# A change to a kernel

A Trainium2 kernel in raw Bass. Each change is traced through the code before it is run; then its result is given, and at the end why.

## The inputs

From the reference program:

~~~python
kernel_name = 'mk_adaln_ffn_d2_seqx_r8_230b3b'
~~~

The reference program's inputs, by name, type and shape:

~~~text
x: float32 [8, 256, 128]
itok_B_0_2: int32 [8]
itok_B_0_8: int32 [8]
L0_cond_W1: float32 [128, 32]
L0_cond_b1: float32 [32]
L0_cond_v: float32 [32]
L0_ffn_gate_weight: float32 [8, 128]
L0_ffn_w1: float32 [8, 512, 128]
L0_ffn_b1: float32 [8, 512]
L0_ffn_w2: float32 [8, 128, 512]
L0_ffn_b2: float32 [8, 128]
L1_cond_W1: float32 [10, 128, 32]
L1_cond_b1: float32 [10, 32]
L1_cond_W2: float32 [10, 32, 128]
L1_cond_b2: float32 [10, 128]
L1_cond_gamma: float32 [10, 128]
L1_cond_beta: float32 [10, 128]
L1_ffn_gate_w: float32 [128, 8]
L1_ffn_w1: float32 [8, 128, 512]
L1_ffn_b1: float32 [8, 512]
L1_ffn_w2: float32 [8, 512, 128]
L1_ffn_b2: float32 [8, 128]
L1_ffn_gamma: float32 [128]
L1_ffn_beta: float32 [128]
~~~

## The kernel

This version passes the check below. Parts that the changes do not touch are left out, as marked.

~~~python
import numpy as np
import concourse.bass as bass
from concourse import mybir
from contextlib import ExitStack
F32 = mybir.dt.float32
F32R = mybir.dt.float32r
BF16 = mybir.dt.bfloat16
F16 = mybir.dt.float16
I32 = mybir.dt.int32
U32 = mybir.dt.uint32
ACT = mybir.ActivationFunctionType
ALU = mybir.AluOpType
AX = mybir.AxisListType
B, S, D, E, H, A = 8, 256, 128, 8, 512, 32
N = B * S
# ... lines 16 to 21 left out
GA = 3
TA = GA * 4
ZC = 7
TS = 256
NTL = GA * 512 * 2 // TS + E - 1
NZ = (E * GA * 512 + TS) // (128 * ZC)
CAP = GA * 512
WS, XS, HS = 64.0, 16.0, 8.0
# ... lines 30 to 32 left out
AT = {
# ... lines 34 to 39 left out
    "x2": 7.5,
# ... lines 41 to 43 left out
    "x2T": 13.0,
# ... lines 45 to 53 left out
    "copied": 0.3,
# ... lines 55 to 66 left out
    "add": 1.5,
# ... lines 68 to 71 left out
    "bis": 2.95,
    "upd": 0.9,
    "tile": 0.3,
    "tdve": 0.2,
    "yo": 1.3,
# ... lines 77 to 83 stand in the diff
NH = 4
NTMP = 3
# ... lines 86 to 91 stand in the diff
    "rank": 13.55, "e": 13.5, "w": 16.6, "x2T": 12.9, "x2a": 13.2, "cT": 20.5, "scatter": 2.0,
}
LATE = {
    "h": 1.5, "act_h": 1.5, "xa": 3.3, "stats": 3.6, "rstd": 4.4, "s1": 5.5, "s2": 7.0, "stats2": 8.5, "rstd2": 9.4,
    "n2a": 9.8, "n2": 11.2, "nT": 13.5, "xn": 12.9, "hi": 13.1, "lo": 13.6, "lg": 15.3, "d": 14.5, "top": 14.7,
    "rank": 17.2, "e": 16.4, "w": 20.6, "x2T": 16.9, "x2a": 17.2, "cT": 24.5, "scatter": 2.0,
}
PLACE = [LATE, MID, MID, {"s1": 5.5, "s2": 7.5, "n2a": 10.2, "lg": 17.6, "d": 17.2, "top": 17.8, "e": 19.0, "w": 21.5}]
def step_order():
    out = []
    for p in range(2):
        out += [(0, e, g, e) for g in range(GA) for e in (2 * p, 2 * p + 1)]
    out += [(0, e, g, e) for g in range(GA) for e in range(4, 8)]
# ... lines 105 to 112 left out
def build_adaln_ffn(nc, t, out):
    STEPS = step_order()
    NS0 = 32
    US = 4 * NS0
    UD = US + 2 * NTL
    UNITS = [("dense", s, c) for s in range(NS0) for c in range(4)]
    UNITS += [("tile", i, h) for i in range(NTL) for h in range(2)]
    UNITS += [("dense", s, c) for s in range(NS0, NS0 + E) for c in range(4)]
# ... lines 121 to 123 left out
    def unit0(s):
        return 4 * s if s < NS0 else UD + 4 * (s - NS0)
    RES = [("dense", s) for s in range(NS0)] + [("tile", i) for i in range(NTL)] + [("dense", s) for s in range(NS0, NS0 + E)]
    res_of = {x: q for q, x in enumerate(RES)}
    def last_unit(q):
        kind, v = RES[q]
        return unit0(v) + 3 if kind == "dense" else US + 2 * v + 1
    with ExitStack() as ctx:
        def sb(name, shape, dt=F32):
            return ctx.enter_context(nc.sbuf_tensor(name, shape, dt))
        def sem(name):
            return ctx.enter_context(nc.semaphore(name))
        scr = [nc.dram_tensor(f"gates{i}", [NT, E, 128], F32, kind="Internal").ap() for i in range(2)]
        acc = sb("acc", [128, N])
# ... lines 138 to 144 left out
        ident = sb("ident", [128, 128])
        identb = sb("identb", [128, 128], BF16)
        gTb = sb("gTb", [E, N])
# ... lines 148 to 173 left out
        gw1 = sb("gw1", [D, E])
# ... lines 175 to 186 left out
        b1f = [sb(f"b1f{i}", [128, 4 * E]) for i in range(2)]
        b2f = sb("b2f", [E, D])
        b2T = [sb(f"b2T{i}", [D, E]) for i in range(2)]
# ... lines 190 to 200 left out
        scx = nc.dram_tensor("sorted_in", [E * CAP + TS, 2 * D], F16, kind="Internal").ap()
        scy = nc.dram_tensor("sorted_out", [NTL * TS, D], F32, kind="Internal").ap()
# ... lines 203 to 219 left out
        it256 = sb("it256", [128, NTL])
        cmp_ = sb("cmp_", [128, NTL, E])
        cmp2 = sb("cmp2", [128, NTL, E])
        tef = sb("tef", [128, 2, NTL])
        tei = sb("tei", [128, 3, NTL], I32)
        wraw = sb("wraw", [128, 2, 1024])
# ... lines 226 to 232 stand in the diff
        wh = whl[:, 0:E * 512].rearrange("p (e n) -> p e n", e=E)
        wl = whl[:, E * 512:2 * E * 512].rearrange("p (e n) -> p e n", e=E)
        w2 = sb("w2", [128, E, 512])
        w2s = w2[:, :, :].rearrange("p e n -> p (e n)").bitcast(F16).rearrange("p (e n) -> p e n", e=E)
        yg = whl[:, :].bitcast(F32)[:, 0:2 * TA * D].rearrange("p (k d) -> p k d", d=D)
        h32 = sb("h32", [128, NH, 512])
        tmp = sb("tmp", [128, NTMP, 512])
# ... lines 240 to 242 left out
        fgr = sb("fgr", [128, 2 * D])
# ... lines 244 to 249 left out
        x2 = sb("x2", [128, 4 * D])
# ... lines 251 to 260 left out
        iota8 = sb("iota8", [128, 4, E])
# ... lines 262 to 264 left out
        bank = [ctx.enter_context(nc.psum_tensor(f"bank{i}", [128, 512], F32)) for i in range(8)]
        ld = {}
# ... lines 267 to 276 left out
        s_tmp = sem("s_tmp")
        s_tma = sem("s_tma")
        s_acc = sem("s_acc")
# ... lines 280 to 291 left out
        t_z = sem("t_z")
        t_zm = sem("t_zm")
        t_sc = sem("t_sc")
        t_xr = [sem(f"t_xr{i}") for i in range(NX)]
        t_tr = sem("t_tr")
# ... lines 297 to 307 stand in the diff
        s_scr1 = [sem(f"s_scr1_{g}") for g in range(NG)]
        s_gtb = [sem(f"s_gtb{i}") for i in range(GA)]
        s_out = sem("s_out")
        p_at = sem("p_at")
        p_th = sem("p_th")
# ... lines 313 to 347 left out
        m_x2T = sem("m_x2T")
# ... lines 349 to 366 left out
        def at(q, pos, fn):
            Q[q].append((pos, len(Q[q]), fn))
        def spread(q, who, pos, step, parts):
            reached = {}
            for n, part in enumerate(parts):
                def fn(eng, n=n, part=part):
                    if n:
                        eng.wait_ge(chain[who][0], reached["n"])
                    ins = part(eng)
                    if n < len(parts) - 1:
                        chain[who][1] += 1
                        reached["n"] = chain[who][1]
                        ins.then_inc(chain[who][0], 1)
                at(q, pos + step * n, fn)
        def is_split(u):
            kind, v, c = UNITS[u]
            return kind == "tile" or c not in FULL[STEPS[v][0]]
# ... lines 384 to 391 left out
        def act_share(u):
            return SHARE0 if u < US else SHARE if u < UD else SHARE1
# ... lines 394 to 396 left out
        def after(name, g):
            return PLACE[g].get(name, AT.get(name))
        terms = []
        kept = sorted(range(ND), key=lambda s: (STEPS[s][2], s))
        for s in range(NS0 + E):
            if s >= ND:
                terms.append((unit0(s) + 4 + LAG + AT["term"], "y", s))
            else:
                terms.append((4 * ND + AT["kept0"] + KEPT * kept.index(s), "y", s))
# ... lines 406 to 421 stand in the diff
        def layer_of(kind, v):
            return STEPS[v][0] if kind == "y" else 1
        done0 = {g: max(i for i, (_, k, v) in enumerate(terms) if group_of(k, v) == g and layer_of(k, v) == 0) + 1
                 for g in range(NG)}
        done1 = {g: max(i for i, (_, k, v) in enumerate(terms) if group_of(k, v) == g) + 1 for g in range(NG)}
        misc = []
        EX = [-40.0, -39.0, -38.0, -37.0, -36.0, -35.0, -34.0, -33.0]
        PT = [-34.5, -33.5]
        PB = [-36.5, -35.5] + [AT["chains"] + AT["batch"] * (b - 2) for b in range(2, B)]
        PD = [0.1, AT["pt"], AT["pt"] + 0.1, AT["pt"] + 0.2, AT["pl"], AT["pl"] + 0.1]
        for b in range(B):
            misc.append((PB[b], ("po", b), (p_no, b + 1)))
            misc.append((PB[b] + PD[1] if b > 1 else PT[b], ("pt", b), (p_ev, b + 1)))
            misc.append((PB[b] + PD[4] if b > 1 else -32.0 + 0.5 * b, ("pl", b), (p_lc, b + 1)))
        B0 = PB[B - 1] + PD[5] + 0.3
        for r in range(17):
            misc.append((B0 + AT["bis"] + 2 * r, ("bis", r), (b_upd, r + 1)))
        PG = B0 + 37.3
        misc.append((PG, ("gT0", 0), (b_ev, 1)))
        for g in range(NG):
            misc.append((M0[g] + after("h", g), ("h", g), (m_hs, 2 * g + 2)))
            misc.append((M0[g] + after("xa", g), ("xa", g), (m_n1, g + 1)))
            misc.append((M0[g] + after("x2T", g), ("x2T", g), in_tmp(where[("x2", g)])))
            misc.append((M0[g] + after("nT", g), ("nT", g), (m_xn, g + 1)))
            misc.append((M0[g] + after("lg", g), ("lg", g), (m_d, g + 1)))
            misc.append((M0[g] + after("cT", g), ("cT", g), (m_cE, g + 1)))
        RK = [M0[g] + after("rank", g) for g in range(GA)]
        for g in range(GA):
            misc.append((RK[g] + 0.75, ("rk", g), (t_te, 1) if g == GA - 1 else (t_ix, g + 1)))
        def tpos(i):
            return max(US - 0.4 + 0.05 * i, US + 2 * i - 5 + AT["tile"])
# ... lines 453 to 459 stand in the diff
        for pos, key, free in misc:
            i = 0 if held[0][0] <= held[1][0] else 1
            mb[key] = (6 + i, held[i][1])
            held[i] = (pos + HOLD.get(key[0], 0.8), free)
        mpos = {key: pos for pos, key, _ in misc}
        def misc_bank(eng, key):
            i, free = mb[key]
            if free is not None:
                eng.wait_ge(free[0], free[1])
            return bank[i]
        regs = {}
        def tile_number(eng, name, i):
# ... lines 472 to 474 left out
            if (name, i) not in regs:
                k, top = {"pe": (0, (E - 1) * 2048), "act": (1, (E - 1) * 4), "sp": (2, E * CAP)}[name]
                n = min(NR, NTL - i)
# ... lines 478 to 484 left out
        def pe_m1(u):
            kind, v, c = UNITS[u]
            o = bank[u % 4]
            def fn(pe):
                if kind == "tile":
# ... lines 490 to 527 left out
        def result_read(eng, q):
            kind, v = RES[q]
# ... lines 530 to 533 left out
            else:
                eng.wait_ge(*in_tmp(where[("y", v)]))
        def pe_m2(u):
            kind, v, c = UNITS[u]
# ... lines 538 to 584 left out
        def act_gelu(u):
            kind, v, c = UNITS[u]
            def fn(act):
# ... lines 588 to 594 left out
                if kind == "tile":
                    for k in range(2):
                        last = act.activation(h32[:, u % NH, k * TS:k * TS + TS], bank[u % 4][:, k * TS:k * TS + TS],
                                              ACT.Gelu, bias=b1f[1][:, 2 * c + k:2 * c + k + 4 * (E - 1) + 1][:, bass.ds(r, 1)],
                                              scale=1.0 / (WS * XS))
# ... lines 600 to 602 left out
                act.activation(h32[:, u % NH, :], bank[u % 4][:, :],
                               ACT.Gelu if layer else ACT.Gelu_apprx_tanh,
                               bias=b1f[layer][:, e * 4 + c:e * 4 + c + 1],
                               scale=1.0 / (WS * XS) if layer else 1.0 / (WS * XP)).then_inc(s_g, 1)
            return fn
        def hi_part(q, u):
            def fn(eng):
                eng.wait_ge(s_g, u + 1)
                slot_free(eng, u)
                dst = h16[:, slot(u), :]
                if q == "act":
                    eng.activation(dst, h32[:, u % NH, :], ACT.Copy, scale=HS).then_inc(s_hia, 1)
                else:
                    eng.tensor_scalar(dst, h32[:, u % NH, :], HS, None, ALU.mult).then_inc(s_hid, 1)
            return fn
        def lo_part(u):
            def fn(dve):
                if HIA[u]:
                    dve.wait_ge(s_hia, nha[u])
                else:
                    dve.wait_ge(s_hid, nhd[u])
                slot_free(dve, u)
                dve.scalar_tensor_tensor(l16[:, slot(u), :], h32[:, u % NH, :], HS, h16[:, slot(u), :],
                                         ALU.mult, ALU.subtract).then_inc(s_lo, 1)
            return fn
        for u in range(NU):
            at("pe", u, pe_m1(u))
            at("pe", u + LAG + AT["m2"], pe_m2(u))
            at("act", u, act_gelu(u))
            if not SPLIT[u]:
                continue
            if HIA[u]:
                at("act", u + AT["hia"], hi_part("act", u))
            else:
                at("dve", u, hi_part("dve", u))
            at("dve", u + (AT["lo0"] if u < B0 + 33 else AT["lo"]), lo_part(u))
        def keep(s):
            def fn(act):
                act.wait_ge(s_m2, 4 * s + 4)
                act.activation(ysv[:, s, :], bank[4 + s % 2][:, :], ACT.Copy).then_inc(s_ysv, 1)
# ... lines 643 to 645 left out
        def gated(i, v):
            def fn(dve):
                if i >= NTMP:
                    dve.wait_ge(s_acc, i - NTMP + 1)
                o = tmp[:, i % NTMP, :]
                j = gslot[i]
                dve.wait_ge(s_G[j % NGS], 16 * (j // NGS + 1))
                if v < ND:
                    dve.wait_ge(s_ysv, v + 1)
                    src = ysv[:, v, :]
                else:
                    q = res_of[("dense", v)]
                    dve.wait_ge(s_m2, last_unit(q) + 1)
                    src = bank[4 + q % 2][:, :]
                layer, e, _, _ = STEPS[v]
                dve.scalar_tensor_tensor(o, src, b2T[layer][:, e:e + 1], Gs[:, j % NGS, :], ALU.add, ALU.mult)\
                    .then_inc(s_tmp, 1)
            return fn
        def copied(i, kind, v):
# ... lines 665 to 677 stand in the diff
            def fn(eng):
                eng.wait_ge(*in_tmp(i))
                if i:
                    eng.wait_ge(s_acc, i)
                if kind == "x2":
                    eng.wait_ge(m_xa, v + 1)
# ... lines 684 to 695 stand in the diff
        def load_gates(j):
            ti = ys[j]
            s = terms[ti][2]
            layer, e, g, _ = STEPS[s]
            def fn(sp):
                if layer == 0:
                    sp.wait_ge(s_scr, 16)
                else:
                    sp.wait_ge(s_scr1[g], 16)
                if j >= NGS:
                    sp.wait_ge(*in_tmp(ys[j - NGS]))
                src = scr[layer][4 * g:4 * g + 4, e:e + 1, :].rearrange("t e p -> e t p")
                sp.dma_start(Gs[:, j % NGS, :].rearrange("q (t p) -> q t p", t=4),
                             src.to_broadcast([128, 4, 128])).then_inc(s_G[j % NGS], 16)
            return fn
        for j, ti in enumerate(ys):
            s = terms[ti][2]
            pos = terms[ys[j - NGS]][0] + 1.5 if j >= NGS else PG + 2
            if STEPS[s][0] == 1:
                jj = [i for i in ys if STEPS[terms[i][2]][0] == 1].index(ti)
                pos = max(pos, US + 36.2 + 2 * jj if jj < 3 else US + 42.2 + 0.1 * jj)
            at("sp", pos, load_gates(j))
        ORDER16 = [5, 6, 7, 0, 1, 2, 3, 4]
        NL = E
# ... lines 720 to 734 left out
        def load_w(k):
            def fn(sp):
                if k >= 2:
                    raw_read(sp, k - 2)
                src = t["w_0"][:, k, :] if k < NL else t["w_1"][:, ORDER16[k - NL], :]
                sp.dma_start(wraw[:, k % 2, :], src).then_inc(s_raw[k % 2], 16)
            return fn
        def scale_w(k):
            def fn(eng):
                eng.wait_ge(s_raw[k % 2], loaded(k))
                raw = wraw[:, k % 2, :]
                if k == 0:
                    eng.activation(raw, raw, ACT.Copy, scale=WS).then_inc(s_ws, 1)
                else:
                    eng.tensor_scalar(raw, raw, WS, None, ALU.mult).then_inc(s_ws, 1)
# ... lines 750 to 753 left out
        def high_w(k):
            raw = wraw[:, k % 2, :]
            w2r, w2h, _ = w2_parts(k)
            def by_act(act):
                act.wait_ge(s_ws, k + 1)
                act.activation(wh[:, k, :], raw[:, 0:512], ACT.Copy)
                act.activation(w2h, w2r, ACT.Copy).then_inc(s_wh, 1)
# ... lines 761 to 768 left out
            def fn(pool):
                pool.wait_ge(s_wh, k + 1)
                pool.tensor_tensor(wl[:, k, :], raw[:, 0:512], wh[:, k, :], ALU.subtract).then_inc(s_w, 1)
                if NF:
                    pool.tensor_scalar(w2[:, k, 0:NF * 128], raw[:, 512:512 + NF * 128], HS, None, ALU.mult)
                pool.tensor_tensor(w2l, w2r, w2h, ALU.subtract).then_inc(s_wv, 1)
            return fn
        last_kept = max(where[("y", s)] for s in range(ND))
        def w16_high(k):
            e = ORDER16[k - NL]
            def fn(act):
                act.wait_ge(s_raw[k % 2], loaded(k))
                act.wait_ge(*in_tmp(last_kept))
                act.activation(w16[:, e * 2048:e * 2048 + 1024], wraw[:, k % 2, :], ACT.Copy, scale=WS).then_inc(s_w16h, 1)
# ... lines 783 to 785 left out
            def fn(dve):
                dve.wait_ge(s_w16h, k - NL + 1)
                dve.scalar_tensor_tensor(w16[:, e * 2048 + 1024:e * 2048 + 2048], wraw[:, k % 2, :], WS,
                                         w16[:, e * 2048:e * 2048 + 1024], ALU.mult, ALU.subtract).then_inc(s_w16, 1)
            return fn
        for k in range(NL + E):
# ... lines 792 to 795 left out
            else:
                at("act", w_pos(k) + AT["w16h"], w16_high(k))
                at("dve", w_pos(k) + AT["w16l"], w16_low(k))
            if k:
                at("sp", -60.0 + k if k < 2 else w_pos(k - 2) + AT["raw"], load_w(k))
        def load_w2b(e):
            def fn(sp):
                if e == 0:
                    sp.wait_ge(s_m2, US)
                raw = t["w_1"][:, e, 512:1024].rearrange("p (c n) -> p c n", c=4)[:, FULL[1][0]:4:2, :]
                sp.dma_start(w2[:, e, 0:256].rearrange("p (c n) -> p c n", c=2), raw).then_inc(s_w2b[e], 16)
            return fn
        def scale_w2b(e):
            def fn(pool):
                pool.wait_ge(s_w2b[e], 16)
                pool.tensor_scalar(w2[:, e, 0:256], w2[:, e, 0:256], WS * HS, None, ALU.mult).then_inc(s_w2f, 1)
            return fn
        for e in range(E):
            at("sp", US + 8.2 + 2.0 * e, load_w2b(e))
            at("pool", US + 14.2 + 2.0 * e, scale_w2b(e))
        for name in ("c0", "c1", "ids", "xtm", "bitc", "ident", "ty", "sel", "identb", "g0"):
# ... lines 817 to 821 left out
        def load_x(eng, g):
            eng.dma_start(acc[:, g * 512:g * 512 + 512], t["xT"][:, g * 512:g * 512 + 512]).then_inc(ld[f"x{g}"], 16)
# ... lines 824 to 844 left out
        def act_loads(act):
# ... lines 846 to 849 left out
            act.dma_start(ty[:, :], t["ids"][0:B].rearrange("(n a) -> n a", a=1)).then_inc(ld["ty"], 16)
            act.dma_start(ident[:, :], t["ident"]).then_inc(ld["ident"], 16)
            act.dma_start(identb[:, :], t["identb"]).then_inc(ld["identb"], 16)
            act.dma_start(gw0[:, :], t["gw0"]).then_inc(ld["g0"], 16)
            act.dma_start(b1f[0][:, :], t["b1_0"]).then_inc(ld["g0"], 16)
# ... lines 855 to 867 stand in the diff
            sp.dma_start(triu[:, :], t["triu"]).then_inc(ld["sort"], 16)
            sp.dma_start(it256[:, :], t["it256"]).then_inc(ld["sort"], 16)
            sp.dma_start(region[:, :], t["region"]).then_inc(ld["sort"], 16)
        zr = scx.rearrange("(n p c) d -> n p (c d)", p=128, c=ZC)
        def sp_zero(i):
            def fn(sp):
                if i == 0:
                    sp.wait_ge(t_zm, 3)
                sp.dma_start(zr[i, :, :], zer[:, :].bitcast(F16)).then_inc(t_z, 16)
            return fn
        def sp_lang(b):
            def fn(sp):
                if b == 0:
                    sp.wait_ge(m_one, 3)
                r = sp.value_load(lid[0:1, b:b + 1], min_val=0, max_val=LANGS - 1)
                sp.dma_start(cw1[:, b, :], t["cw1"][bass.ds(r, 1), :, :].rearrange("a p c -> p (a c)")).then_inc(ld["lang"], 16)
                sp.dma_start(cb1[:, b:b + 1], t["cb1"][bass.ds(r, 1), :].rearrange("a p -> p a")).then_inc(ld["lang"], 16)
                sp.dma_start(cw2[0:A + 1, b, :], t["cw2"][bass.ds(r, 1), :, :].rearrange("a p c -> p (a c)"))\
                    .then_inc(ld["lang"], 16)
            return fn
        def sp_scales(sp):
            sp.wait_ge(p_no, B)
            for b in range(B):
                r = sp.value_load(lid[0:1, b:b + 1], min_val=0, max_val=LANGS - 1)
                sp.dma_start(gbc[:, b, :], t["gbc"][bass.ds(r, 1), :].to_broadcast([128, 2 * D])).then_inc(ld["lang"], 16)
        def behind(k):
            return w_pos(k - 2) + AT["raw"] + 0.1
# ... lines 895 to 901 left out
        def warm(pe, n):
            for _ in range(n):
                pe.matmul(bank[7][:, 0:128], onesb[:, :], onesb[:, :], start=True, stop=True)
        def pe_prologue(pe):
# ... lines 906 to 908 left out
            for g in range(NG):
                pe.wait_ge(ld[f"x{g}"], 16)
                last = pe.matmul(bank[0][g * A:g * A + A, :], w1c[:, :], acc[:, g * 512:g * 512 + 512], start=True, stop=True)
# ... lines 912 to 915 left out
            for p in range(2):
                last = pe.matmul(bank[4][0:B, 0:S], vz[:, p * B:p * B + B], attn[:, p * S:p * S + S],
# ... lines 918 to 920 left out
            pe.wait_ge(ld["ident"], 16)
            pe.wait_ge(p_row, 1)
            for l in range(2):
                last = pe.transpose(bank[5][:, l * B:l * B + B], rows[:, l * 128:l * 128 + 128], ident[0:B, 0:B])
# ... lines 925 to 944 left out
            def fn(pe):
                o = misc_bank(pe, ("po", b))
                if b == 0:
                    pe.wait_ge(ld["xtm"], 16)
                    pe.wait_ge(p_one, 2)
                pe.wait_ge(p_ex, 2 * b + 2)
                for j in range(2):
                    for l in range(2):
                        last = pe.matmul(o[:, j * 256:j * 256 + D + 1], ET(b)[:, l * S + j * 128:l * S + j * 128 + 128],
                                         xtm[:, 2 * b + l, :], start=(l == 0), stop=(l == 1))
                last.then_inc(p_po, 1)
            return fn
        def trans(b):
            def fn(pe):
                o = misc_bank(pe, ("pt", b))
                pe.wait_ge(p_no, b + 1)
                for j in range(2):
                    last = pe.transpose(o[:, j * 128:j * 128 + 128], ptm[:, b % 2, j * 128:j * 128 + 128], ident[:, :])
                last.then_inc(p_tr, 1)
            return fn
        def logit(b):
            def fn(pe):
                o = misc_bank(pe, ("pl", b))
                if b == 0:
                    pe.wait_ge(ld["g0"], 32)
                pe.wait_ge(p_ev, b + 1)
                for j in range(2):
                    last = pe.matmul(o[:, j * E:j * E + E], pT[:, b % 2, j * 128:j * 128 + 128], gw0[:, :],
                                     start=True, stop=True)
                last.then_inc(p_lg, 1)
            return fn
        def evac(b):
            def fn(act):
                act.wait_ge(p_tr, b + 1)
                if b >= 2:
                    act.wait_ge(p_lg, b - 1)
                    act.wait_ge(p_x, b - 1)
                act.activation(pT[:, b % 2, :], bank[mb[("pt", b)][0]][:, 0:256], ACT.Copy).then_inc(p_ev, 1)
            return fn
        def norm(b):
            def fn(dve):
                def ln(ins):
                    link(dve, "dve", ins)
                pb = bank[mb[("po", b)][0]]
                dve.wait_ge(p_po, b + 1)
                if b >= 2:
                    dve.wait_ge(p_tr, b - 1)
                ln(dve.tensor_tensor(rr[:, b % 2, 0, :], pb[:, D:512:256], maskt[:, b, 512:514], ALU.mult))
                ln(dve.reciprocal(rr[:, b % 2, 1, :], rr[:, b % 2, 0, :]))
                for j in range(2):
                    last = dve.tensor_scalar(ptm[:, b % 2, j * 128:j * 128 + 128], pb[:, j * 256:j * 256 + D],
                                             rr[:, b % 2, 1, j:j + 1], None, ALU.mult)
                last.then_inc(p_no, 1)
            return fn
        def xsplit(b):
            def fn(dve):
                dve.wait_ge(p_ev, b + 1)
                o_h = xh[:, b // 4, (b % 4) * S:(b % 4) * S + S]
                o_l = xl[:, b // 4, (b % 4) * S:(b % 4) * S + S]
                link(dve, "dve", dve.tensor_scalar(o_h, pT[:, b % 2, :], XP, None, ALU.mult))
                dve.scalar_tensor_tensor(o_l, pT[:, b % 2, :], XP, o_h, ALU.mult, ALU.subtract).then_inc(p_x, 1)
            return fn
        def logcopy(b):
            def fn(dve):
                dve.wait_ge(p_lg, b + 1)
                dve.tensor_copy(L32[:, 2 * b * E:2 * b * E + 2 * E], bank[mb[("pl", b)][0]][:, 0:2 * E]).then_inc(p_lc, 1)
# ... lines 1011 to 1021 left out
        def act_prologue(act):
# ... lines 1023 to 1026 left out
            act.activation(attn, bank[0][:, :], ACT.Tanh, bias=b1c[:, :]).then_inc(p_th, 1)
            act.wait_ge(p_col, 1)
        def act_exponent(i):
            def fn(act):
                act.wait_ge(p_pm, i + 1)
                for l in range(2):
                    act.activation(ET(i)[:, l * S:l * S + S], bank[EB[i]][:, l * S:l * S + S], ACT.Exp,
                                   bias=scol[:, l * B + i:l * B + i + 1], scale=-1.0).then_inc(p_ex, 1)
                if i == B - 1:
                    act.wait_ge(ld["g0"], 32)
# ... lines 1037 to 1041 left out
        def dve_prologue(dve):
# ... lines 1043 to 1057 left out
            dve.tensor_copy(rows, bank[4][0:B, 0:S]).then_inc(p_row, 1)
# ... lines 1059 to 1062 left out
            dve.tensor_copy(scol[:, :], bank[5][:, 0:NT]).then_inc(p_col, 1)
# ... lines 1064 to 1073 left out
            def fn(dve):
                def ln(ins):
                    link(dve, "dve", ins)
                if r == 0:
                    dve.wait_ge(ld["bitc"], 16)
                    dve.wait_ge(p_lc, B)
                    dve.tensor_scalar(junk[:, 0, :], L32[:, :], 0.0, None, ALU.is_ge, ALU.add, accum_out=cnt3[:, 0, 0:1])\
                        .then_inc(b_cnt, 1)
                    return
                dve.wait_ge(b_upd, r)
                for i in range(3 if r > 1 else 1):
                    last = dve.tensor_scalar(junk[:, i, :], L2[:, :], cand[:, i:i + 1].bitcast(F32), None, ALU.is_ge,
                                             ALU.add, accum_out=cnt3[:, r % 2, i:i + 1])
                last.then_inc(b_cnt, 1)
            return fn
        def bis_sum(r):
            def fn(pe):
                o = misc_bank(pe, ("bis", r))
                if r == 0:
                    pe.wait_ge(p_one, 1)
                pe.wait_ge(b_cnt, r + 1)
                n = 3 if r > 1 else 1
                pe.matmul(o[:, 0:n], onesb[:, :], cnt3[:, r % 2, 0:n], start=True, stop=True).then_inc(b_sum, 1)
# ... lines 1097 to 1131 left out
        def gates0_T(pe):
            o = misc_bank(pe, ("gT0", 0))
            pe.wait_ge(b_upd, 17)
            pe.transpose(o[:, 0:128], G0[:, :], ident[:, :]).then_inc(b_gt, 1)
        def gates0_ev(act):
            act.wait_ge(b_gt, 1)
            act.activation(gT0[:, :], bank[mb[("gT0", 0)][0]][:, 0:128], ACT.Copy,
                           scale=1.0 / (WS * HS)).then_inc(b_ev, 1)
# ... lines 1140 to 1145 left out
        def mid(g):
            m = M0[g]
            def pe_h(pe):
                o = misc_bank(pe, ("h", g))
                if g == 0:
                    pe.wait_ge(ld["lang"], 16 * 4 * B)
                pe.wait_ge(s_acc, done0[g])
# ... lines 1153 to 1156 left out
            def act_h(act):
                o = bank[mb[("h", g)][0]]
                act.wait_ge(m_h, g + 1)
                if g == 0:
                    act.wait_ge(ld["lang"], 16 * 4 * B)
# ... lines 1162 to 1164 left out
                for i in range(2):
                    b = 2 * g + i
                    act.activation(hTs[0:A, i * S:i * S + S], o[0:A, i * S:i * S + S], ACT.Relu,
                                   bias=cb1[:, b:b + 1]).then_inc(m_hs, 1)
# ... lines 1169 to 1195 left out
                def fn(pool):
                    pool.wait_ge(ready, g + 1)
                    link(pool, "pool", pool.tensor_scalar(rs[:, k, :], mv[:, k, :, 1], EPS, None, ALU.add))
                    pool.tensor_tensor(rs[:, k, :], rs[:, k, :], mhalf[:, :], ALU.pow).then_inc(done, 1)
                return fn
            def dve_s1(dve):
                o = bank[mb[("xa", g)][0]]
                dve.wait_ge(m_mv, g + 1)
                if g == 0:
                    dve.wait_ge(ld["lang"], 16 * 4 * B)
# ... lines 1206 to 1211 left out
            def dve_s2(dve):
                dve.wait_ge(m_n1, g + 1)
                dve.wait_ge(m_rs, g + 1)
                if g:
                    dve.wait_ge(m_x2T, g)
# ... lines 1217 to 1246 left out
            def act_rows(act):
                act.wait_ge(m_n2, g + 1)
                act.activation(rows_of(0), n2f[:, :].rearrange("p (t d) -> p t d", t=4), ACT.Copy).then_inc(m_xh, 1)
# ... lines 1250 to 1253 left out
            def pe_x2T(pe):
# ... lines 1255 to 1258 left out
                last.then_inc(m_x2T, 1)
# ... lines 1260 to 1265 left out
            def act_xn(act):
# ... lines 1267 to 1270 left out
                act.activation(xn32[:, :], o[:, :], ACT.Copy, scale=1.0 / XS).then_inc(m_xn, 1)
# ... lines 1272 to 1275 left out
            def pe_lg(pe):
                o = misc_bank(pe, ("lg", g))
                if g == 0:
                    pe.wait_ge(ld["gw1"], 16)
# ... lines 1280 to 1293 left out
            def choice():
# ... lines 1295 to 1298 left out
                def _(dve):
                    dve.wait_ge(m_d, g + 1)
                    if g == 0:
                        dve.wait_ge(ld["iota8"], 16)
# ... lines 1303 to 1340 left out
            def weights():
# ... lines 1342 to 1366 left out
                def _(dve):
                    dve.tensor_tensor(cw[:, :, :], oh[:, 0, :, :], oh[:, 1, :, :], ALU.add).then_inc(m_cw, 1)
                return parts
            def pe_cT(pe):
                o = misc_bank(pe, ("cT", g))
                pe.wait_ge(m_cw, g + 1)
                pe.transpose(o[0:32, 0:128], cw[:, :, :].rearrange("p t e -> p (t e)"), ident[:, :]).then_inc(m_cT, 1)
            def act_cE(act):
# ... lines 1375 to 1377 left out
                act.activation(cwT[:, :], bank[mb[("cT", g)][0]][0:32, 0:128], ACT.Copy,
                               scale=1.0 if g < GA else 1.0 / (WS * HS)).then_inc(m_cE, 1)
# ... lines 1380 to 1382 left out
            def sp_gtb(sp):
                sp.wait_ge(s_scr1[g], 16)
                sp.dma_start(gTb[:, g * 512:g * 512 + 512].rearrange("e (t p) -> e t p", p=128),
                             scr[1][4 * g:4 * g + 4, :, :].rearrange("t e p -> e t p")).then_inc(s_gtb[g], 16)
# ... lines 1387 to 1417 left out
        def pe_rank(g):
            def fn(pe):
                o = misc_bank(pe, ("rk", g))
                pe.wait_ge(m_oh, g + 1)
                pe.wait_ge(ld["sort"], 48)
                sl = slice(4 * g, 4 * g + 4)
                pe.matmul(o[:, 0:4 * E], triu[:, :], OB[:, sl, :].rearrange("p t e -> p (t e)"), start=True, stop=False)
                last = pe.matmul(o[:, 0:4 * E], onesb[:, :], cumb[:, sl, :].rearrange("p t e -> p (t e)"),
                                 start=False, stop=True)
                if g == GA - 1:
                    last = pe.matmul(o[:, 4 * E:5 * E], onesb[:, :], cumb[:, TA, :], start=True, stop=True)
                last.then_inc(t_rk, 1)
            return fn
        def rank(g):
            sl = slice(4 * g, 4 * g + 4)
            def add_region(dve):
                dve.wait_ge(t_rk, g + 1)
                if g == 0:
                    dve.wait_ge(ld["sort"], 48)
# ... lines 1437 to 1452 left out
        def _(dve):
            dve.wait_ge(t_zm, 3)
            dve.wait_ge(t_rk, GA)
# ... lines 1456 to 1463 left out
        def _(dve):
            dve.tensor_scalar(e8[:, 2, :], e8[:, 0, :], -1.0, float(CAP), ALU.mult, ALU.add)
            return dve.tensor_tensor_scan(e8[:, 1, :], e8[:, 0, :], zer[:, 0:E], 0.0, ALU.add, ALU.add)
        @tiles
        def _(dve):
            return dve.tensor_tensor(cmp_[:, :, :], e8[:, 1:2, :].to_broadcast([128, NTL, E]),
                                     it256[:, :].unsqueeze(2).to_broadcast([128, NTL, E]), ALU.is_le)
        @tiles
        def _(dve):
            dve.tensor_reduce(tef[:, 0, :], cmp_[:, :, :], AX.X, ALU.add)
            return dve.tensor_tensor(cmp2[:, :, :], cmp_[:, :, :], e8[:, 2:3, :].to_broadcast([128, NTL, E]), ALU.mult)
        @tiles
        def _(dve):
            return dve.tensor_reduce(tef[:, 1, :], cmp2[:, :, :], AX.X, ALU.add)
        @tiles
        def _(dve):
            dve.tensor_scalar(tei[:, 0, :], tef[:, 0, :], float(E - 1), 2048.0, ALU.min, ALU.mult)
            dve.tensor_scalar(tei[:, 1, :], tef[:, 0, :], float(E - 1), 4.0, ALU.min, ALU.mult)
            return dve.tensor_tensor(tef[:, 1, :], tef[:, 1, :], it256[:, :], ALU.add)
# ... lines 1483 to 1486 left out
        def places(fn):
            place_parts.append(fn)
# ... lines 1489 to 1501 left out
        def _(dve):
            return dve.tensor_reduce(pk2[:, :, :], OH[:, :, :, :], AX.X, ALU.add)
        @places
        def _(dve):
            return dve.tensor_tensor(pk2[:, :, :], pk2[:, :, :], pk[:, :, :], ALU.add)
# ... lines 1507 to 1510 left out
            def fn(pool):
                if i == 4 * g and k == 0:
                    pool.wait_ge(t_ix, g + 1)
                    pool.wait_ge(m_xs, g + 1)
                    if g == 0:
                        pool.wait_ge(t_z, 16 * NZ)
                pool.indirect_dma_start(scx, bass.IndirectOffsetOnAxis(idx[:, k, i:i + 1], 0), xs[:, i, :], None)\
                    .then_inc(t_sc, 16)
            return fn
        for g in range(GA):
            at("pe", mpos[("rk", g)], pe_rank(g))
            spread("dve", "dve", RK[g] + AT["rankd"], 0.15, rank(g))
            for n in range(8):
                at("pool", RK[g] + after("scatter", g) + (0.9 * n if g < GA - 1 else 0.01 * n), scatter(g, 4 * g + n // 2, n % 2))
        spread("dve", "dve", RK[GA - 1] + 1.75, 0.15, tile_parts)
        spread("dve", "dve", US + 12.3, 0.4, place_parts)
        def dve_fgs(dve):
            dve.wait_ge(ld["fgr"], 16)
# ... lines 1529 to 1536 stand in the diff
        def tile(i):
            p = tpos(i)
            def sp_in(sp):
                if i == 0:
                    sp.wait_ge(t_sc, 16 * 2 * TA)
# ... lines 1542 to 1545 left out
                r = tile_number(sp, "sp", i)
                sp.dma_start(xr[:, i % NX, :, :], scx[bass.ds(r, TS), :].rearrange("(z p) d -> p z d", p=128))\
                    .then_inc(t_xr[i % NX], 16)
            def pe_t(pe):
                o = misc_bank(pe, ("t", i))[:, :].bitcast(F16)
# ... lines 1551 to 1556 left out
                        last = pe.transpose(o[:, c:c + 128], xr[:, i % NX, z, k * D:k * D + D], ident16[:, :])
                last.then_inc(t_tr, 1)
            def evac_x(eng):
                if i >= NX:
                    eng.wait_ge(s_m1, US + 2 * (i - NX) + 2)
                eng.wait_ge(t_tr, i + 1)
# ... lines 1563 to 1577 stand in the diff
            at("dve", US + 2 * i + 1 + LAG + AT["yo"], dve_y)
            at("sp", US + 2 * i + 1 + LAG + 1.7, sp_out)
        for i in range(NTL):
            tile(i)
        def gather(i, k):
# ... lines 1583 to 1590 stand in the diff
                    .then_inc(t_yg[i], 16)
            return fn
        def weigh(i):
            def fn(dve):
                n = 2 * i
                if i >= 2:
                    dve.wait_ge(t_moe, i - 1)
                dve.wait_ge(t_yg[i], 32)
                dve.tensor_scalar(mo1[:, i % 2, :], yg[:, n, :], wA[:, i, 0:1], None, ALU.mult).then_inc(t_mo1, 1)
                dve.wait_ge(t_mo1, i + 1)
                n += 1
                dve.scalar_tensor_tensor(mo[:, i % 2, :], yg[:, n, :], wA[:, i, 1:2], mo1[:, i % 2, :],
                                         ALU.mult, ALU.add).then_inc(t_mo, 1)
            return fn
# ... lines 1605 to 1623 stand in the diff
            at("dve", WP[i], weigh(i))
            at("pe", WP[i] + AT["moe"], moe(i))
        def pool_consts(pool):
            pool.memset(selr[:, :].bitcast(F32), 0.0).then_inc(t_zm, 1)
            pool.memset(hr[:, B * 128:B * 128 + 2 * S].bitcast(F32), 0.0).then_inc(t_zm, 1)
# ... lines 1629 to 1634 left out
            pool.wait_ge(m_one, 3)
            pool.memset(base[:, :], float(np.float32(np.e)))
            link(pool, "pool", pool.memset(mhalf[:, :], -0.5))
            pool.wait_ge(ld["ident"], 16)
            pool.tensor_copy(ident16[:, :], ident[:, :]).then_inc(t_zm, 1)
# ... lines 1640 to 1646 stand in the diff
                sp.wait_ge(s_acc, done1[g])
                sp.dma_start(out[:, g * 512:g * 512 + 512], acc[:, g * 512:g * 512 + 512]).then_inc(s_out, 16)
            return fn
        for g in range(NG):
            at("sp", 1000 + g, store(g))
# ... lines 1652 to 1654 left out
        for q in Q.values():
            q.sort(key=lambda x: (x[0], x[1]))
# ... lines 1657 to 1677 left out
def constants():
# ... lines 1679 to 1683 left out
    mask = np.where(allowed, 0.0, BIG).astype(np.float32)
    cnt = allowed.sum(axis=1).astype(np.float32)
# ... lines 1686 to 1700 left out
    return {
# ... lines 1702 to 1704 left out
        "ident": np.eye(128, dtype=np.float32),
        "identb": bf(np.eye(128)),
        "bitc": np.broadcast_to(bits.reshape(1, 48).astype(np.int32), (128, 48)).copy(),
        "iota8": np.broadcast_to(np.arange(E, dtype=np.float32), (128, 4, E)).copy(),
        "triu": bf(np.triu(np.ones((128, 128)), 1)),
        "region": np.broadcast_to(CAP * np.arange(E, dtype=np.float32), (128, E)).copy(),
        "it256": np.broadcast_to(TS * np.arange(NTL, dtype=np.float32), (128, NTL)).copy(),
# ... lines 1712 to 1759 left out
~~~

## The check

Each version is built for the chip and then run in the instruction-level simulator with its race detector on. The run must end, and the outputs must be finite and agree with the reference within bounds. A version can fail by a data race, a semaphore race, a deadlock, NaN or inf, wrong values, a read of memory that it has not written, or a refusal by the build. The simulator fills memory that was never written with NaN and refuses most reads of bytes that still belong to an earlier tile.

## Change 1, to the kernel above

~~~diff
--- before.py
+++ after.py
@@ -77,7 +77,7 @@
     "w16l": 3.4,
     "w16h": 1.7,
     "raw": 2.6,
-    "weigh": 6.5,
+    "weigh": 5.0,
     "moe": 2.2,
 }
 LAG = 3
@@ -86,6 +86,7 @@
 NGS = 6
 ND = 12
 NX = 3
+NY = 3
 MID = {
     "h": 1.6, "act_h": 1.5, "xa": 3.1, "stats": 3.6, "rstd": 4.4, "s1": 4.6, "s2": 5.6, "stats2": 6.7, "rstd2": 7.6,
     "n2a": 7.8, "n2": 8.9, "nT": 10.9, "xn": 10.4, "hi": 10.5, "lo": 11.0, "lg": 12.3, "d": 11.5, "top": 11.7,
@@ -226,7 +227,7 @@
         wr = wraw[:, :, :].rearrange("p a n -> p (a n)")
         xr = wr.bitcast(F16)[:, 0:NX * 512].rearrange("p (k z d) -> p k z d", k=NX, z=2)
         xt = sb("xt", [128, NX, 2 * TS], F16)
-        yo = sb("yo", [128, 2, 2 * D])
+        yo = sb("yo", [128, NY, 2 * D])
         mo1 = sb("mo1", [128, 2, D])
         mo = sb("mo", [128, 2, D])
         whl = sb("whl", [128, 2 * E * 512], F16)
@@ -297,11 +298,13 @@
         t_xl = sem("t_xl")
         t_fg = sem("t_fg")
         t_yo = sem("t_yo")
-        t_ys = [sem(f"t_ys{i}") for i in range(2)]
+        t_ys = [sem(f"t_ys{i}") for i in range(NY)]
         t_yg = [sem(f"t_yg{i}") for i in range(TA)]
         t_mo1 = sem("t_mo1")
         t_mo = sem("t_mo")
         t_moe = sem("t_moe")
+        t_b2 = sem("t_b2")
+        s_ab = sem("s_ab")
         s_raw = [sem(f"s_raw{i}") for i in range(2)]
         s_G = [sem(f"s_G{i}") for i in range(NGS)]
         s_scr = sem("s_scr0")
@@ -406,16 +409,17 @@
         M0 = [4.0 * max(s for s in range(NS0) if STEPS[s][2] == g) + 10 for g in range(NG)]
         MO = UD + 4.0
         WP = [MO + AT["weigh"] + 1.7 * i for i in range(TA)]
+        BP = [US - 0.46, US - 0.44, US + 5.1]
         for g in range(NG):
             terms.append((M0[g] + after("x2a", g), "x2", g))
         for g in range(GA):
-            terms.append((WP[4 * g + 3] + AT["moe"] + 0.2, "moe", g))
+            terms.append((WP[4 * g + 3] + AT["moe"] + 0.8, "moe", g))
         terms.sort(key=lambda x: x[0])
         where = {(k, v): i for i, (_, k, v) in enumerate(terms)}
         ys = [i for i, (_, k, _) in enumerate(terms) if k == "y"]
         def in_tmp(i):
-            gated = terms[i][1] == "y"
-            return (s_tmp if gated else s_tma), sum((k == "y") == gated for _, k, _ in terms[:i + 1])
+            mine = terms[i][1]
+            return (s_tmp if mine == "y" else s_tma), sum(k == mine for _, k, _ in terms[:i + 1])
         gslot = {ti: j for j, ti in enumerate(ys)}
         def group_of(kind, v):
             return STEPS[v][2] if kind == "y" else v
@@ -453,7 +457,8 @@
         for i in range(NTL):
             misc.append((tpos(i), ("t", i), (t_xl, i + 1)))
         for g in range(GA):
-            misc.append((WP[4 * g] + AT["moe"], ("moe", g), in_tmp(where[("moe", g)])))
+            misc.append((WP[4 * g] + AT["moe"], ("moe", g), (s_acc, where[("moe", g)] + 1)))
+            misc.append((BP[g], ("b2", g), (s_ab, g + 1)))
         misc.sort(key=lambda x: x[0])
         HOLD = {"xa": 4.5, "moe": 7.5, "bis": 1.8, "rk": 2.0}
         mb, held = {}, [(-1e9, None), (-1e9 + 1, None)]
@@ -665,13 +670,8 @@
             def fn(act):
                 if i >= NTMP:
                     act.wait_ge(s_acc, i - NTMP + 1)
-                if kind == "moe":
-                    act.wait_ge(t_moe, 4 * v + 4)
-                    src = bank[mb[("moe", v)][0]]
-                else:
-                    act.wait_ge(m_x2T, v + 1)
-                    src = bank[mb[("x2T", v)][0]]
-                act.activation(tmp[:, i % NTMP, :], src[:, :], ACT.Copy).then_inc(s_tma, 1)
+                act.wait_ge(m_x2T, v + 1)
+                act.activation(tmp[:, i % NTMP, :], bank[mb[("x2T", v)][0]][:, :], ACT.Copy).then_inc(s_tma, 1)
             return fn
         def add(i, kind, v):
             g = group_of(kind, v)
@@ -684,12 +684,32 @@
                 a = acc[:, g * 512:g * 512 + 512]
                 eng.tensor_tensor(a, a, tmp[:, i % NTMP, :], ALU.add).then_inc(s_acc, 1)
             return fn
+        def add_moe(i, g):
+            def fn(dve):
+                dve.wait_ge(t_moe, 4 * g + 4)
+                dve.wait_ge(s_ab, g + 1)
+                dve.wait_ge(s_acc, i)
+                a = acc[:, g * 512:g * 512 + 512]
+                dve.tensor_tensor(a, a, bank[mb[("moe", g)][0]][:, :], ALU.add).then_inc(s_acc, 1)
+            return fn
+        def add_b2(g):
+            def fn(dve):
+                dve.wait_ge(t_b2, g + 1)
+                dve.wait_ge(s_acc, max(done0[g], where[("x2", g)] + 1))
+                a = acc[:, g * 512:g * 512 + 512]
+                dve.tensor_tensor(a, a, bank[mb[("b2", g)][0]][:, :], ALU.add).then_inc(s_ab, 1)
+            return fn
+        for g in range(GA):
+            at("dve", BP[g] + 0.02, add_b2(g))
         for i, (pos, kind, v) in enumerate(terms):
             if kind == "y":
                 at("dve", pos, gated(i, v))
+            elif kind == "x2":
+                at("act", pos + AT["copied"], copied(i, kind, v))
             else:
-                at("act", pos + AT["copied"], copied(i, kind, v))
-            if i + 1 in done0.values():
+                at("dve", pos + 0.05, add_moe(i, v))
+                continue
+            if i + 1 in done0.values() or (kind == "y" and v >= NS0):
                 at("dve", pos + 0.05, add(i, kind, v))
             else:
                 at("pool", pos + AT["add"], add(i, kind, v))
@@ -855,13 +875,13 @@
         at("sp", -100, sp_loads)
         at("sp", -57.5, sp_loads2)
         at("act", -101, act_loads)
-        for name in ("b2T0", "b2T1", "b2f1", "b1f1", "gw1", "fgr", "iota8", "sort", "lang"):
+        for name in ("bias", "gw1", "fgr", "iota8", "sort", "lang"):
             load_sem(name)
         def sp_consts(sp):
             for i in range(2):
-                sp.dma_start(b2T[i][:, :], t[f"b2T_{i}"]).then_inc(ld[f"b2T{i}"], 16)
-            sp.dma_start(b2f[:, :], t["b2_1"]).then_inc(ld["b2f1"], 16)
-            sp.dma_start(b1f[1][:, :], t["b1_1"]).then_inc(ld["b1f1"], 16)
+                sp.dma_start(b2T[i][:, :], t[f"b2T_{i}"]).then_inc(ld["bias"], 16)
+            sp.dma_start(b2f[:, :], t["b2_1"]).then_inc(ld["bias"], 16)
+            sp.dma_start(b1f[1][:, :], t["b1_1"]).then_inc(ld["bias"], 16)
             sp.dma_start(gw1[:, :], t["gw1"]).then_inc(ld["gw1"], 16)
             sp.dma_start(fgr[:, :], t["fgr"].to_broadcast([128, 2 * D])).then_inc(ld["fgr"], 16)
             sp.dma_start(iota8[:, :, :], t["iota8"]).then_inc(ld["iota8"], 16)
@@ -1529,8 +1549,8 @@
             dve.tensor_scalar(fgr[:, :], fgr[:, :], XS, None, ALU.mult).then_inc(t_fg, 1)
         at("dve", 60.2, dve_fgs)
         def dve_b2(dve):
+            dve.wait_ge(ld["bias"], 64)
             for i in range(2):
-                dve.wait_ge(ld[f"b2T{i}"], 16)
                 last = dve.tensor_scalar(b2T[i][:, :], b2T[i][:, :], WS * HS, None, ALU.mult)
             link(dve, "dve", last)
         at("dve", 50.3, dve_b2)
@@ -1563,15 +1583,15 @@
                 o = bank[mb[("t", i)][0]][:, :].bitcast(F16)
                 eng.tensor_copy(xt[:, i % NX, :], o[:, 0:2 * TS]).then_inc(t_xl, 1)
             def dve_y(dve):
-                if i >= 2:
-                    dve.wait_ge(t_ys[i % 2], 16 * (i // 2))
+                if i >= NY:
+                    dve.wait_ge(t_ys[i % NY], 16 * (i // NY))
                 dve.wait_ge(s_m2, US + 2 * i + 2)
-                dve.tensor_scalar(yo[:, i % 2, :], bank[4 + res_of[("tile", i)] % 2][:, 0:2 * D], 1.0 / (WS * HS), None,
+                dve.tensor_scalar(yo[:, i % NY, :], bank[4 + res_of[("tile", i)] % 2][:, 0:2 * D], 1.0 / (WS * HS), None,
                                   ALU.mult).then_inc(t_yo, 1)
             def sp_out(sp):
                 sp.wait_ge(t_yo, i + 1)
                 sp.dma_start(scy[i * TS:i * TS + TS, :].rearrange("(z p) d -> p z d", p=128),
-                             yo[:, i % 2, :].rearrange("p (z d) -> p z d", z=2)).then_inc(t_ys[i % 2], 16)
+                             yo[:, i % NY, :].rearrange("p (z d) -> p z d", z=2)).then_inc(t_ys[i % NY], 16)
             at("sp", p - 1 if i < NX else tpos(i - NX) + 0.5, sp_in)
             at("pe", mpos[("t", i)], pe_t)
             at("dve", p + AT["tdve"], evac_x)
@@ -1583,8 +1603,8 @@
             n = 2 * i + k
             def fn(pool):
                 if n == 0:
-                    for z in range(2):
-                        pool.wait_ge(t_ys[z], 16 * ((NTL + 1 - z) // 2))
+                    for z in range(NY):
+                        pool.wait_ge(t_ys[z], 16 * ((NTL + NY - 1 - z) // NY))
                     pool.wait_ge(t_pl, 1)
                     pool.wait_ge(s_m2, US)
                 pool.indirect_dma_start(yg[:, n, :], None, scy, bass.IndirectOffsetOnAxis(idx2[:, k, i:i + 1], 0))\
@@ -1605,19 +1625,20 @@
         def moe(i):
             g = i // 4
             def fn(pe):
-                if i % 4 == 0:
-                    o = misc_bank(pe, ("moe", g))
-                    pe.wait_ge(s_gtb[g], 16)
-                    pe.wait_ge(ld["b2f1"], 16)
-                else:
-                    o = bank[mb[("moe", g)][0]]
-                if i % 4 == 0:
-                    pe.matmul(o[:, :], b2f[:, :], gTb[:, g * 512:g * 512 + 512], start=True, stop=False,
-                              skip_group_check=True)
-                o = o[:, (i % 4) * 128:(i % 4) * 128 + 128]
+                o = misc_bank(pe, ("moe", g)) if i % 4 == 0 else bank[mb[("moe", g)][0]]
                 pe.wait_ge(t_mo, i + 1)
-                pe.matmul(o, mo[:, i % 2, :], ident[:, :], start=False, stop=(i % 4 == 3), skip_group_check=True).then_inc(t_moe, 1)
-            return fn
+                pe.transpose(o[:, (i % 4) * 128:(i % 4) * 128 + 128], mo[:, i % 2, :], ident[:, :]).then_inc(t_moe, 1)
+            return fn
+        def b2_term(g):
+            def fn(pe):
+                o = misc_bank(pe, ("b2", g))
+                pe.wait_ge(s_gtb[g], 16)
+                if g == 0:
+                    pe.wait_ge(ld["bias"], 64)
+                pe.matmul(o[:, :], b2f[:, :], gTb[:, g * 512:g * 512 + 512], start=True, stop=True).then_inc(t_b2, 1)
+            return fn
+        for g in range(GA):
+            at("pe", mpos[("b2", g)], b2_term(g))
         for i in range(TA):
             at("pool", MO + 1.6 * i, gather(i, 0))
             at("pool", MO + 1.6 * i + 0.8, gather(i, 1))
@@ -1640,7 +1661,7 @@
         at("pool", -99, pool_consts)
         at("pool", -98, pool_loads)
         def act_b1(act):
-            act.wait_ge(ld["b1f1"], 16)
+            act.wait_ge(ld["bias"], 64)
         at("act", 100, act_b1)
         def store(g):
             def fn(sp):
~~~

### Trace

1. The diff, hunk by hunk.
   - `AT["weigh"]` goes from 6.5 to 5.0, and `NY = 3` is added.
   - `yo` gets three slots, and `t_ys` three semaphores. `t_b2` and `s_ab` are new.
   - `BP` gives queue positions for b2. The moe term moves by 0.6. `in_tmp` counts per kind.
   - The misc banks: moe is freed by `s_acc`, and ("b2", g) is a new holder of bank 6 or 7.
   - `copied` keeps only x2.
   - `add_moe` and `add_b2` read PSUM into `acc` on DVE. Adds of steps v >= NS0 move from Pool to DVE.
   - Four load semaphores become `ld["bias"]`, waited at 64.
   - `dve_y`, `sp_out` and `gather` use NY.
   - `moe` becomes a transpose, and `b2_term` is a separate matmul.

2. Numbers. NTL = 12*512//256... that is GA*512*2//256 + 7 = 12 + 7 = 19. US = 128, UD = 128 + 38 = 166, MO = 170. WP[i] = 175 + 1.7i. From `step_order`, steps 12 to 23 hold experts 4 to 7 of groups 0, 1, 2, so M0 is 70, 86, 102 for those groups. The lines placing group 3 are left out; with steps 24 to 31 M0[3] is 134.

3. `yo` slots. Does a slot get rewritten under its DMA? `dve_y` for i = 3 waits `t_ys[0]` >= 16, i = 4 waits `t_ys[1]` >= 16, i = 18 waits `t_ys[0]` >= 96; slot 0 was used by i = 0, 3, 6, 9, 12, 15, six DMAs, 96. Each semaphore has one DMA in flight, since the next writer needs the full count first. The Trainium skill's DMA page asks for one semaphore per in-flight slot, and that holds. `gather` waits (19+2-z)//3: 7, 6, 6 for z = 0, 1, 2. Tiles with i%3 = 0 are 0..18, seven; 1 gives six; 2 gives six. Sum 19. The growth is 1 KiB per partition; the total cannot be formed.

4. `ld["bias"]`. Four DMAs each add 16: two b2T, b2f, b1f[1]. Every printed waiter asks for 64, so no waiter passes on a partial count. `b2_term` waits only for g = 0, but g = 1, 2 follow on the same PE queue. Uses of the old names in left-out lines cannot be checked.

5. `in_tmp`. `s_tma` is now incremented only by `copied`, which runs only for x2. For x2 the count is of x2 terms; for y it is of y terms on `s_tmp`. The call for moe is gone from misc and from `add`, as `add_moe` replaces it. No printed wait asks for a count nobody produces.

6. `acc` and the `s_acc` chain. Term i waits `s_acc` >= i and adds one, on Pool or DVE; `add_moe` does `dve.wait_ge(s_acc, i)` and increments, so the chain has no gap after `continue`. Slots of tmp: `gated(i)` needs `s_acc` >= i-2, so term i-3 has been added; a moe index simply leaves its slot unused. DVE adds of v >= NS0 wait `in_tmp(i)`, the gated write's own semaphore, which closes the same-engine read after write.

7. Does `add_b2` race, being outside the chain? It writes `acc[g]` for g < 3. Its wait is `max(done0[g], where[("x2", g)] + 1)`. The remaining terms of group g are moe only if layer-1 dense steps all lie in another group; `GA` covers groups 0 to 2 by tiles, and the eight steps past NS0 are the last group's. Then the next access to `acc[g]` is `add_moe`, which waits `s_ab` >= g+1. `store` waits `done1[g]`, which includes the moe term, hence `s_ab` too. Readers of `acc[g]` for the middle must already precede the x2 add, which waits `m_xa`. Concurrent `s_acc` adds touch other columns. Closed.

8. b2 on PE. `o` is bank 6 or 7, 512 fp32 columns, one bank, start=True and stop=True. `gTb` rows come by `s_gtb[g]` >= 16. The old code waited on the same semaphore at WP + 2.2, now at 127.54, 127.56 and 133.1. Is it too early, so that PE blocks on something behind it? cT stands at 94.5 (LATE), 106.5 and 122.5; the load follows the evacuation and the gate store. Group 2 has about 10 units. The position of `sp_gtb` is left out; nothing printed places PE work beyond 133 before it. If it is merely late, PE only waits.

9. Bank rotation around US. b2(0) takes one bank and b2(1) the other, held until 128.34 and 128.36. t0 at 127.6 takes b2(0)'s bank and waits `s_ab` >= 1; t1 waits `s_ab` >= 2; t2 waits `t_xl` >= 1. On DVE `add_b2(0)` is at 127.56, `add_b2(1)` at 127.58, and the evacuation of t0 at 127.8. The adds need PE items at 127.54 and 127.56, both ahead of t0. x2(1) is at 99.2 plus Pool's 1.5, long before. No cycle. At 133.1 b2(2) takes t3's bank and waits `t_xl` >= 4; t5 at 133.3 takes t4's bank; its evacuation on DVE is at 131.5, ahead. `add_b2(2)` is at 133.12. The next holder waits `s_ab` >= 3.

10. The moe tail. moe(0) is at 177.2 with hold 7.5, moe(4) at 184.0 in the other bank, moe(8) at 190.8 in the first bank, waiting `s_acc` >= where(moe 0)+1. `add_moe(0)` sits at 183.15 on DVE; PE's moe(3) sits at 182.3; weigh(3) at 180.1. weigh(4) at 181.8 waits `t_moe` >= 3, that is moe(2) at 180.6. weigh(5) at 183.5 waits moe(3), 182.3. Does `add_moe(0)` on DVE block something PE needs before 182.3? PE items up to there need gelu parts and gated reads placed earlier on DVE. The last `add_moe` at 196.75 waits moe(11) at 195.9. No cycle.

11. Earlier weigh. weigh(0) at 175 still waits `t_yg[0]` >= 32. The gather at 170 needs the last output store at 169.7, fed by `dve_y(18)` at 128+36+1+3+1.3 = 169.3. Order is kept by semaphores, not positions.

12. The transpose. `mo` is fp32 and `ident` fp32, so the result is mo transposed into 128 fp32 columns of `o`. Nothing accumulates across the four, and the Trainium skill's PSUM page says packed transposes into one bank are fine. `add_moe` reads after `t_moe` >= 4g+4, so DVE does not read the bank during any of these four PE writes. Its operands are one SBUF and one PSUM, legal on VectorE. The b2 product plus the expert sum is the old total, now split into two fp32 adds.

13. Weighing. No fault was met. The riskiest new access is `add_b2` on `acc[g]` outside the term chain, closed by its `max(done0[g], ...)` wait and by `dve.wait_ge(s_ab, g + 1)` in `add_moe`. What remains is the unseen position of `sp_gtb` and the space total. The forecast is that the version passes.

Verdict before the run: it passes the check (chance of passing: 87 in 100).

### Result

The version passed the check. It also gave the right result on a Trainium2 chip.

## Why change 1 passed

A near version deadlocked:

~~~text
DeadlockException: Deadlock detected!
simulate(): machine quiescent with 8 timeline(s) still parked — deadlock:
  Core 0: DVE waits for an instruction of its own.
  Core 0: DVE is stuck at I-8402 (TensorTensor, kernel.py:685): s_acc (Sem109) is 41 and must be >= 42. DVE I-8402 (TensorTensor, kernel.py:685) would add 1, but DVE is stuck at it; 5 more instructions would add to it.
  Core 0: PE is stuck at I-5283 (Matmult, kernel.py:1630): t_mo (Sem155) is 9 and must be >= 10. DVE I-8411 (TensorScalarPtr, kernel.py:1622) would add 1, but comes 5 instructions after I-8402, where DVE is stuck; 2 more instructions would add to it.
[cut]
~~~

From that version to this one:

~~~diff
--- before.py
+++ after.py
@@ -414,5 +414,5 @@
             terms.append((M0[g] + after("x2a", g), "x2", g))
         for g in range(GA):
-            terms.append((WP[4 * g + 3] + AT["moe"] + 0.2, "moe", g))
+            terms.append((WP[4 * g + 3] + AT["moe"] + 0.8, "moe", g))
         terms.sort(key=lambda x: x[0])
         where = {(k, v): i for i, (_, k, v) in enumerate(terms)}
@@ -708,5 +708,5 @@
                 at("act", pos + AT["copied"], copied(i, kind, v))
             else:
-                at("dve", pos + 0.6, add_moe(i, v))
+                at("dve", pos + 0.05, add_moe(i, v))
                 continue
             if i + 1 in done0.values() or (kind == "y" and v >= NS0):
~~~

Each accumulation, `add` or `add_moe`, waits for `s_acc` to reach its own index in the sorted `terms`, and DVE runs its queue in position order. So adds that share DVE must stand there in index order. With `at("dve", pos + 0.05, add_moe(i, v))`, the moe add gets the same 0.05 offset as the DVE `add` of late dense terms, so one `pos` fixes both orders.

The near version sorted the moe term at `+ 0.2` but queued its add at `pos + 0.6`. For g = 1 this gives index position 189.3 and queue position 189.9. A dense term sorted after 189.3 and before 189.85 gets the higher index, yet its add, queued 0.05 after its own position, comes earlier on DVE. That matches I-8402, the `add` TensorTensor, needing 42 at 41: term 41 is likely `add_moe(1)`, queued behind it. The 47 terms leave I-8402 plus five more, as the message counts. The dense term is likely step 36, at 189 plus the left-out `AT["term"]`. PE's wait for `t_mo` 10 follows, because `weigh(9)` at 190.3 is also behind.

Here the term sorts at 189.9 and queues at 189.95. The rule comes from the code; the message confirms the self-wait.

The trace in hindsight. No step's claims are false. The forecast rested on steps 6 and 10. Step 6 found that `s_acc` has "no gap", and step 10 set `add_moe` against PE. Neither compared the DVE queue order of `add_moe` with that of the dense `add`, the one place the near version broke; step 13 names `add_b2` instead. The recounted positions 183.15, 196.75, 127.54 and 133.1 hold. Step 7, on which group the last eight steps belong to, and step 8, on `sp_gtb`, rested on left-out lines; step 9 left `done0` and the kept terms' positions untested. The pass settles those doubts and the space total, and the chip gave the right result too.

To carry over. When an add chained by a counted semaphore moves onto the same in-order queue as other links of that chain, compare each link's queue position with its index order; differing offsets can make the engine wait for itself.
